# A change to a kernel

A Trainium2 kernel in raw Bass. Each change is traced through the code before it is run; then its result is given, and at the end why.

## The inputs

The reference program's inputs, by name, type and shape:

~~~text
L0_attn_x: float32 [4, 1024, 256]
L0_attn_q_w: float32 [256, 256]
L0_attn_k_w: float32 [256, 256]
L0_attn_v_w: float32 [256, 256]
L0_attn_q_b: float32 [256]
L0_attn_k_b: float32 [256]
L0_attn_v_b: float32 [256]
L0_attn_out_w: float32 [256, 256]
L0_attn_out_b: float32 [256]
L0_ffn_ln1_w: float32 [256]
L0_ffn_ln2_w: float32 [256]
L0_ffn_Wq: float32 [256, 256]
L0_ffn_Wk: float32 [256, 256]
L0_ffn_Wv: float32 [256, 256]
L0_ffn_Wo: float32 [256, 256]
L0_ffn_A: float32 [256, 16]
L0_ffn_B: float32 [16, 1024]
L0_ffn_W_in_base: float32 [1024, 256]
L0_ffn_W_up_base: float32 [1024, 256]
L0_ffn_W_down: float32 [256, 1024]
~~~

## The kernel

This version passes the check below. Parts that the changes do not touch are left out, as marked.

~~~python
from collections import namedtuple
from contextlib import ExitStack
import numpy as np
import concourse.bass as bass
from concourse import mybir
F32 = mybir.dt.float32
BF16 = mybir.dt.bfloat16
F32R = mybir.dt.float32r
ALU = mybir.AluOpType
ACT = mybir.ActivationFunctionType
AX = mybir.AxisListType
P = 128
B, S, D = 4, 1024, 256
H, HD = 16, 16
# ... lines 15 to 19 left out
CT = CH // P
HALVES = S // CH
GH = 4
GROUPS = B * H // GH
GD = GH * HD
NG = H // GH
ST = S // P
VW = 32
PARTS = 3
HALF = P // 2
# ... lines 30 to 35 left out
SLOTS = 2 * STACKS
# ... lines 37 to 50 left out
    def sb(self, name, shape, dt=F32, ctx=None):
        return (ctx or self.ctx).enter_context(self.nc.sbuf_tensor(name, shape, dt))
    def ps(self, name, shape, ctx, dt=F32):
        return ctx.enter_context(self.nc.psum_tensor(name, shape, dt))
    def sem(self, name):
        return self.ctx.enter_context(self.nc.semaphore(name))
def build(nc, a, out):
    with ExitStack() as ctx:
        p = Program(nc, ctx, a, out)
        p.q_scr = [nc.dram_tensor(f"q_scr{n}", (2, B * D, S), F32, kind="Internal").ap() for n in range(2)]
        p.k_scr = [nc.dram_tensor(f"k_scr{n}", (2, B * D, S), F32, kind="Internal").ap() for n in range(2)]
        p.v_scr = [nc.dram_tensor(f"v_scr{n}", (B * HALVES, P, CT * H * VW), F32, kind="Internal").ap() for n in range(2)]
        p.att_scr = [nc.dram_tensor(f"att_scr{n}", (GROUPS, S, GD), F32, kind="Internal").ap() for n in range(2)]
        p.u_scr = nc.dram_tensor("u_scr", (B * S, D), F32, kind="Internal").ap()
        p.zT_scr = nc.dram_tensor("zT_scr", (D, B * S), F32, kind="Internal").ap()
# ... lines 66 to 72 stand in the diff
        p.ks = [p.sb("k0", K_SHAPE, F32R)]
        p.va = [p.sb(f"v{s}", [P, ST, GH, VW]) for s in range(VSETS)]
# ... lines 75 to 81 stand in the diff
        p.ones_in = p.sem("ones_in")
        p.waits_apart = p.sem("waits_apart")
        with nc.Block() as block:
# ... lines 85 to 99 left out
def constants(p, block):
# ... lines 101 to 103 left out
    def load_x(sp, n):
        lo, hi = x_rows[n]
        sp.dma_start(p.x_all[:, lo // P:hi // P, :], p.a["x"][lo:hi, :].rearrange("(t p) c -> p t c", p=P)).then_inc(p.x_in[n], 16)
    p.load_x = load_x
    p.constants_set, p.ident_made, p.rows_clear = p.sem("constants_set"), p.sem("ident_made"), p.sem("rows_clear")
# ... lines 109 to 115 left out
    def _(pool):
        nc.gpsimd.memset(p.eps[:, 0:1], LN_EPS).then_inc(p.constants_set, 1)
        nc.gpsimd.memset(p.eps[:, 1:2], RMS_EPS).then_inc(p.constants_set, 1)
# ... lines 119 to 125 stand in the diff
                                    pattern=[[-1, P]], channel_multiplier=1).then_inc(made, 1)
        for form, step in ((0, -1), (1, 1)):
            nc.gpsimd.affine_select(out=p.causal[:, form, :], in_=p.causal[:, form, :], compare_op=ALU.is_ge, fill=MASKED, base=0,
                                    pattern=[[step, P]], channel_multiplier=-step).then_inc(shaped, 1)
        clear_rows(p, p.qs[0], p.ks[0], p.rows_clear)
    def place_constants(sp):
        sp.wait_ge(p.rows_clear, 2)
        set_ones(p, sp, p.ks[0], p.ones_in)
        sp.wait_ge(shaped, 3)
        for j in range(2):
            for half in range(2):
                to, of = slice(j * HALF, (j + 1) * HALF), slice(half * HALF, (half + 1) * HALF)
                sp.dma_start(p.pick[to, half, :], p.ident_bf[of, :]).then_inc(p.masks_in, 16)
                for form in range(2):
                    sp.dma_start(p.masks[form][to, half, :], p.causal[of, form, :]).then_inc(p.masks_in, 16)
    p.place_constants = place_constants
def clear_rows(p, q, k, done):
    p.nc.gpsimd.memset(q[:].bitcast(F32).rearrange("p c h t -> p (c h t)"), 0.0).then_inc(done, 1)
    p.nc.gpsimd.memset(k[:].bitcast(F32).rearrange("p h t -> p (h t)"), 0.0).then_inc(done, 1)
def set_ones(p, eng, k, done):
# ... lines 146 to 152 stand in the diff
def rows_in(w):
    return w.rearrange("(k p) n -> p k n", p=P)
def load_qk(p, sp, layer, g, q, k):
    for j in range(len(Q_HALVES)):
        load_part(p, sp, layer, g, q, k, j)
def load_part(p, sp, layer, g, q, k, j):
    s, of = g % SLOTS, min(g, GROUPS - 1)
    base, rows = s % 2 * HALF, slice(of * GD, (of + 1) * GD)
    to = slice(base + j * HD, base + (j + 1) * HD)
    for c in range(HALVES):
        sp.dma_start(q[to, c, :, :].bitcast(F32), p.q_scr[layer][Q_HALVES[j], rows, c * CH:(c + 1) * CH].rearrange("(h d) t -> d h t", d=HD)).then_inc(p.qk_in[layer][s], 16)
    sp.dma_start(k[to, :, :].bitcast(F32), p.k_scr[layer][K_HALVES[j], rows, :].rearrange("(h d) t -> d h t", d=HD)).then_inc(p.qk_in[layer][s], 16)
# ... lines 165 to 170 left out
def load_v(p, sp, layer, g):
    s, (b, hg) = g % VSETS, divmod(g, NG)
    for h in range(HALVES):
        sp.dma_start(p.va[s][:, h * CT:(h + 1) * CT, :, :].rearrange("p t h c -> p t (h c)"),
                     p.v_scr[layer][b * HALVES + h].rearrange("p (t n) -> p t n", t=CT)[:, :, hg * GH * VW:(hg + 1) * GH * VW]).then_inc(p.v_in[layer][s], 16)
def store_v(sp, scr, b, h, vout, stored):
    sp.dma_start(scr[bass.ds(b * HALVES + h, 1), :, :].rearrange("o p n -> p (o n)"), vout[:].rearrange("p t h c -> p (t h c)")).then_inc(stored, 16)
def project_rope(p, block):
    nc, a = p.nc, p.a
    with ExitStack() as ctx:
        def sb(name, shape, dt=F32):
            return p.sb("r_" + name, shape, dt, ctx)
        def sem(name):
            return p.sem("r_" + name)
        NAMES = ("v", "q", "qr", "k", "kr")
        w = sb("w", [P, len(NAMES), KC, D])
        w_half = [sb(f"w_{n}", [P, len(NAMES), KC, D], F32R) for n in ("hi", "lo")]
# ... lines 188 to 196 left out
        xnT = [[sb(f"xnT_{n}{h}", [P, KC, CH], F32R) for n in ("hi", "lo")] for h in range(2)]
# ... lines 198 to 260 left out
        def _(pool):
# ... lines 262 to 270 left out
            for j in range(len(NAMES)):
                pool.wait_ge(hi_made, j + 1)
                nc.gpsimd.tensor_tensor(w_half[1][:, j, :, :], w[:, j, :, :], w_half[0][:, j, :, :].bitcast(F32), ALU.subtract).then_inc(lo_made, 1)
# ... lines 274 to 276 left out
        def _(act):
# ... lines 278 to 291 left out
            def round_turned(b, h):
                act.wait_ge(t_done, chunk(b, h) + 1 + AHEAD)
                nc.scalar.copy(xnT[h][0][:], t_ps[:]).then_inc(hi_done, 1)
            def first_part(b, h, u):
# ... lines 296 to 298 left out
                nc.scalar.copy(parts[u][:, 0, :], t_sum[k][:]).then_inc(part_done[0], 1)
# ... lines 300 to 308 left out
            act.wait_ge(p.constants_set, 6)
# ... lines 310 to 313 left out
            for j in range(len(NAMES)):
                nc.scalar.copy(w_half[0][:, j, :, :], w[:, j, :, :]).then_inc(hi_made, 1)
# ... lines 316 to 319 left out
        def _(dve):
# ... lines 321 to 327 left out
            def invert(b, h):
                n = chunk(b, h)
                dve.wait_ge(sd_done, n + 1)
                nc.vector.reciprocal(rstd[h][:], sd[h][:]).then_inc(rstd_done, 1)
                dve.wait_ge(rstd_done, 2 * n + 1)
                nc.vector.scalar_tensor_tensor(shift[h][:], mv[h][:, :, 0], -1.0, rstd[h][:], ALU.mult, ALU.mult).then_inc(rstd_done, 1)
            def rest_turned(b, h):
                dve.wait_ge(hi_done, chunk(b, h) + 1)
                nc.vector.tensor_tensor(xnT[h][1][:], t_ps[:], xnT[h][0][:].bitcast(F32), ALU.subtract).then_inc(lo_done, 1)
            def turn_by_angle(b, h, u):
# ... lines 338 to 341 left out
                nc.vector.scalar_tensor_tensor(t_cos[k][:], pair_ps[k][:, 0, :], bias[:, j, m:m + 1], cos[:, cols],
                                               ALU.add, ALU.mult).then_inc(cos_done, 1)
                nc.vector.scalar_tensor_tensor(t_sin[k][:], pair_ps[k][:, 1, :], bias[:, j + 1, m:m + 1], sin[:, cols],
                                               ALU.add, ALU.mult).then_inc(sin_done, 1)
            def take_rest(b, h, u):
                k, n = u % 2, unit(b, h, u)
                dve.wait_ge(part_done[0], n + 1)
                nc.vector.tensor_tensor(parts[u][:, 1, :], t_sum[k][:], parts[u][:, 0, :].bitcast(F32), ALU.subtract).then_inc(part_done[1], 1)
# ... lines 350 to 389 left out
        def _(pe):
            def turn(b, h):
# ... lines 392 to 439 left out
def attention(p, block, layer, causal, before, behind):
    nc = p.nc
    va, att_scr, qk_in, v_in = p.va, p.att_scr[layer], p.qk_in[layer], p.v_in[layer]
    with ExitStack() as ctx:
        def sb(name, shape, dt=F32):
            return p.sb(f"a{layer}_" + name, shape, dt, ctx)
        def sem(name):
# ... lines 447 to 465 stand in the diff
        def pair_of(g):
            s = g % SLOTS
            return qs[s // 2], ks[s // 2], s % 2 * HALF
        last_copy = pair_of(GROUPS)
# ... lines 470 to 478 left out
        def pieces_of(g, kt, c):
            lo = first_q(kt, c)
            out = []
            if causal and c * CH + lo == kt * P:
                out.append((kt, 0, GH, lo, lo + P))
                lo += P
            if lo < CH:
                n = heads_a_bank(CH - lo)
                rest = [(kt, h, n, lo, CH) for h in range(0, GH, n)]
                out += [rest[h] for h in (0, 2, 1, 3)] if on_both(g, n) else rest
            return out
        def units_of(c):
            out = []
            for qt in range(c * CT, (c + 1) * CT):
                width = (qt + 1) * P if causal else S
                for lo in range(0, width, SLOT * CH):
                    hi = min(lo + SLOT * CH, width)
                    n = 1 if hi - lo > CH else min(GH, SLOT * heads_a_bank(hi - lo))
                    out += [(qt, h, n, lo, hi) for h in range(0, GH, n)]
            return out
        def ring_of(g, c):
            done_before = (g, 0) if c else (g - 1, 1)
            turned = (g + 1, 0) if c else (g, 1)
            units = units_of(c) if g + 1 < GROUPS else []
            tiles = key_tiles(c)
            columns = [GH * (CH - first_q(kt, c)) for kt in tiles]
            area = [n * (hi - lo) for qt, h, n, lo, hi in units]
            out, done, u = [], 0, 0
            for i, kt in enumerate(tiles):
                here = []
                done += columns[i]
                while u < len(units) and sum(area[:u + 1]) <= done:
                    here.append(("max", *units[u]))
                    u += 1
                if i == 0 and g >= 0 and turned[0] < GROUPS:
                    here.insert(1, ("turn", *turned))
                if i == 1 and done_before[0] >= 0:
                    here.append(("out", *done_before))
                if g == GROUPS - 1:
                    here += [("front", n) for n, at in enumerate(behind.FRONT) if at == (c, i)]
                out.append(here)
            assert u == len(units)
            return out
# ... lines 522 to 541 stand in the diff
        def bank_of(number):
            first = slot(number) * SLOT
            return ring[first // 2][:, first % 2:first % 2 + SLOT, :]
        piece_number, step_number, step_end = {}, {}, {}
        for g, c in halves:
            for kt in key_tiles(c):
                step_number[g, c, kt] = len(step_number)
# ... lines 549 to 574 stand in the diff
                if g == 0:
                    load_qk(p, sp, layer, 3, qs[1], ks[1])
                if g:
# ... lines 578 to 586 left out
                if g == NG + 1:
                    for c in range(HALVES):
                        sp.wait_ge(stored[c], 16 * NG)
                    behind.load_first(sp)
            store(GROUPS - 1, 1)
            for c in range(HALVES):
                sp.wait_ge(stored[c], 16 * GROUPS)
# ... lines 594 to 620 stand in the diff
                        number = front_number[behind.FRONT_ACT]
                        act.wait_ge(ring_full, number + 1)
                        behind.act_in_front(act, bank_of(number))
        @block.vector
        def _(dve):
            def maximum(g, number, qt, h, heads, lo, hi):
# ... lines 627 to 629 left out
                dve.wait_ge(ring_full, number + 1)
# ... lines 631 to 634 left out
                elif heads * width == CH:
                    scores = ps[:, 0, :].rearrange("p (n w) -> p n w", w=width)
                else:
                    scores = ps[:, :, 0:width]
# ... lines 639 to 687 stand in the diff
                for half in (form, 1 - form):
                    cols = slice(half * HALF, P) if form == 0 else slice(0, (half + 1) * HALF)
                    rows, first = slice(base, base + HALF), half == form
# ... lines 691 to 694 left out
            def score(g, number, qt, h, heads, first, end):
# ... lines 696 to 701 left out
                for i in range(heads):
                    for lo in range(first, end, CH):
                        hi = min(end, lo + CH)
                        added = diagonal and not filled and hi == end
                        bank, at = ((lo - first) // CH, 0) if width > CH else (i // in_bank, i % in_bank * width)
# ... lines 707 to 717 stand in the diff
                            mask(ps[:, bank, :].rearrange("p (n w) -> p n w", n=in_bank), base, 0, True)
                        last = nc.tensor.matmul(ps[:, bank, at:at + hi - lo], q[rows, qt // CT, h + i, qt % CT * P:(qt % CT + 1) * P], k[rows, h + i, lo:hi],
                                                start=not filled, stop=i % in_bank == in_bank - 1 if filled else not added)
                        if added:
                            last = mask(ps[:, bank, at + hi - lo - P:at + hi - lo].unsqueeze(1), base, 0, False)
                last.then_inc(ring_full, 1)
            def keys_by_queries(g, c, kt):
                for piece in pieces_of(g, kt, c):
                    _, h, heads, lo, hi = piece
                    n, width = piece_number[g, c, piece], hi - lo
                    diagonal = causal and c * CH + lo == kt * P
                    q, k, base = last_copy if on_both(g, heads) and h >= GH // 2 else pair_of(g)
                    rows = slice(base, base + AROWS)
# ... lines 731 to 737 stand in the diff
                            pe.wait_ge(exp_done, n - SB + 1)
                        if diagonal and i == 0:
                            mask(s_ps[n % SB][:].rearrange("p (n w) -> p n w", n=heads), base, 1, True)
                        ps = s_ps[n % SB][:, i * width:(i + 1) * width]
                        last = nc.tensor.matmul(ps, k[rows, h + i, kt * P:(kt + 1) * P], q[rows, c, h + i, lo:hi],
# ... lines 743 to 754 stand in the diff
            def weigh(g, c, kt, queries=None):
                j, (lo, hi) = step_number[g, c, kt], queries or (first_q(kt, c), CH)
                pe.wait_ge(exp_done, step_end[g, c, kt])
                if kt == 0:
                    if g or c:
                        pe.wait_ge(o_copied, HALVES * g + c)
# ... lines 761 to 767 left out
            def ring_work(g, where, entries):
                for entry in entries:
                    number = ring_number[where, entry]
                    kind, *rest = entry
                    if kind == "max":
                        yield from score(g, number, *rest)
                    elif kind == "turn":
# ... lines 775 to 783 stand in the diff
                        yield 0
                        turn_out(*rest, number)
            def begin(products):
                return [products, next(products, None)]
# ... lines 788 to 835 left out
            pe.wait_ge(p.ones_in, 16 * 2)
# ... lines 837 to 851 left out
        last_bank, last_o = ring[0][:, 0, :], o_ps[:]
        def scored(eng):
# ... lines 854 to 863 stand in the diff
        def last_divide(dve):
            o_t = last_bank.rearrange("p (n c) -> p n c", c=VW)
            dve.wait_ge(ring_full, last_out + 1)
            dve.wait_ge(stored[1], 16 * (GROUPS - 1))
            p.nc.vector.reciprocal(rden[1][:], o_t[:, :, HD]).then_inc(rden_done, 1)
            dve.wait_ge(rden_done, HALVES * GROUPS)
# ... lines 870 to 876 stand in the diff
        def buffers_free(eng):
            for c in range(HALVES):
                eng.wait_ge(stored[c], 16 * GROUPS)
        return Ended(ring_read, pieces_read, buffers_free, scored, last_copy_o, last_turn, last_divide)
def load_attention(sp, scr, b, h, att, loaded):
    for hg in range(NG):
        sp.dma_start(att[:, :, hg * GD:(hg + 1) * GD],
                     scr[bass.ds(b * NG + hg, 1), h * CH:(h + 1) * CH, :].rearrange("o (t p) c -> p (o t) c", p=P)).then_inc(loaded, 16)
def tile_of(x, n):
    return x[:, bass.ds(n, 1), :].rearrange("p o c -> p (o c)")
class ProjectionInputs:
    def __init__(self, p, lasting):
        def sb(name, shape):
            return p.sb("f_" + name, shape, F32, lasting)
# ... lines 891 to 903 left out
        self.loaded, self.scaled = p.sem("f_w_loaded"), p.sem("f_w_scaled")
    def prepare(self, pool):
        nc, a = self.p.nc, self.p.a
        for n, t in self.w.items():
# ... lines 908 to 913 stand in the diff
            for kc in range(KC):
                t = self.w[name][:, kc, :]
# ... lines 916 to 921 stand in the diff
    def load_first(self, sp):
        for h in range(HALVES):
# ... lines 924 to 926 left out
    def front_products(self, pe, n, ps):
# ... lines 928 to 935 left out
        else:
            rows = ps.rearrange("p k (t c) -> p (k t) c", c=D)
            for t in range(CT):
                for kc in range(KC):
                    yield D
# ... lines 941 to 947 stand in the diff
        else:
# ... lines 949 to 955 stand in the diff
            for t in range(CT):
                nc.vector.bn_aggr(self.mv[0][0][:, t, :], self.stats[0][0][:, t, :]).then_inc(self.mv_done[0], 1)
def project_ffn(p, block, inputs, before):
    nc = p.nc
    with ExitStack() as ctx:
        def sb(name, shape, dt=F32):
            return p.sb("f_" + name, shape, dt, ctx)
        def sem(name):
            return p.sem("f_" + name)
# ... lines 965 to 1056 left out
        def _(act):
# ... lines 1058 to 1071 left out
            def front_copy(b, h):
                act.wait_ge(att_turned, chunk(b, h) + 1 + AHEAD)
                nc.scalar.copy(attT[h][:], attT_ps[:]).then_inc(attT_done, 1)
            def split(b, h, i):
                k, n = i % 2, unit(b, h, i)
                act.wait_ge(parts_free[i], 16 * (chunk(b, h) + 1))
                act.wait_ge(unit_done, n + 1)
                nc.scalar.copy(parts[i][:, 0, :], unit_ps[k][:]).then_inc(part_done[0], 1)
            def step(b, h, norms, front):
                act.wait_ge(zT_free[h], 16 * (b + 1))
                act.wait_ge(z_turned, chunk(b, h) + 1 + AHEAD)
                nc.scalar.copy(zT[h][:], zT_ps[:]).then_inc(zT_done, 1)
# ... lines 1084 to 1108 left out
        def _(dve):
# ... lines 1110 to 1118 left out
            def invert(b, h, j):
                n = chunk(b, h)
                dve.wait_ge(sd_done[j], n + 1)
                nc.vector.reciprocal(rstd[j][h][:], sd[j][h][:]).then_inc(rstd_done[j], 1)
            def take_y(b, h):
# ... lines 1124 to 1126 left out
                nc.vector.tensor_tensor(y[h][:], row_ps[:], obias[:].unsqueeze(1).broadcast_to([P, CT, D]), ALU.add).then_inc(y_done, 1)
                dve.wait_ge(y_done, n + 2)
                moments(b, h, 0, lambda tile, t: y[h][:, t, :], None)
            def norm_y(b, h):
# ... lines 1131 to 1133 left out
                for t in range(CT):
                    nc.vector.tensor_scalar(yn[h][:, t, :], y[h][:, t, :], mv[0][h][:, t, 0:1], rstd[0][h][:, t:t + 1],
                                            ALU.subtract, ALU.mult).then_inc(yn_done, 1)
            def norm_x1(b, h):
# ... lines 1138 to 1140 left out
                nc.vector.tensor_tensor(scaled[h][:], mv[1][h][:, :, 1], rstd[1][h][:], ALU.mult).then_inc(scaled_done, 1)
                dve.wait_ge(scaled_done, n + 1)
                nc.vector.tensor_tensor(square[h][:], scaled[h][:], rstd[1][h][:], ALU.mult).then_inc(square_done, 1)
                dve.wait_ge(u_free[h], 16 * (b + 1))
                for t in range(CT):
                    nc.vector.tensor_scalar(u[h][:, t, :], tile_of(p.x_all, n * CT + t), mv[1][h][:, t, 0:1],
                                            rstd[1][h][:, t:t + 1], ALU.subtract, ALU.mult).then_inc(u_done, 1)
            def take_rest(b, h, i):
                k, n = i % 2, unit(b, h, i)
                dve.wait_ge(part_done[0], n + 1)
                nc.vector.tensor_tensor(parts[i][:, 1, :], unit_ps[k][:], parts[i][:, 0, :].bitcast(F32), ALU.subtract).then_inc(part_done[1], 1)
            def step(b, h, norms, front):
# ... lines 1153 to 1158 left out
                nc.vector.tensor_copy(vout[h][:, :, :, 0:HD], row_ps[:].rearrange("p t (h c) -> p t h c", c=HD)).then_inc(v_copied, 1)
# ... lines 1160 to 1183 left out
        def _(pe):
            def turn(ps, src, done):
# ... lines 1186 to 1188 left out
                last.then_inc(done, 1)
# ... lines 1190 to 1193 left out
            def by_tokens(srcT, weight, done):
# ... lines 1195 to 1198 left out
                last.then_inc(done, 1)
# ... lines 1200 to 1246 left out
class FfnWeights:
    def __init__(self, p, lasting, passing):
        def sb(name, shape, dt=F32, ctx=lasting):
            return p.sb("g_" + name, shape, dt, ctx)
        self.p = p
        shapes = {"gate": [P, KC, F], "up": [P, KC, F], "down": [P, FC, D], "a": [P, KC, P]}
        self.hi = {n: sb(f"hi_{n}", shape, F32R) for n, shape in shapes.items()}
        self.lo = {n: sb(f"lo_{n}", shape, F32R) for n, shape in shapes.items()}
# ... lines 1255 to 1261 left out
        self.whole = sb("whole", [P, KC * F])
# ... lines 1263 to 1274 left out
        self.loaded, self.stepped = p.sem("g_w_loaded"), p.sem("g_w_stepped")
# ... lines 1276 to 1278 left out
    def prepare(self, pool):
        nc, a, whole = self.p.nc, self.p.a, self.whole
        def step(instruction):
            self.steps += 1
            instruction.then_inc(self.stepped, 1)
            pool.wait_ge(self.stepped, self.steps)
# ... lines 1285 to 1299 stand in the diff
        self.split(step, "a", whole[:, 0:KC * P])
# ... lines 1301 to 1313 stand in the diff
    FRONT_ACT = 3
    def front_products(self, pe, n, ps):
        nc = self.p.nc
# ... lines 1317 to 1328 left out
        else:
            for kc in range(KC):
                yield CH
                last = nc.tensor.matmul(ps[:, 0, :], self.woa[:, kc, :], self.attT[:, kc, :], start=kc == 0, stop=kc == KC - 1)
# ... lines 1333 to 1339 stand in the diff
        elif n <= KC:
            self.ready(dve)
# ... lines 1342 to 1348 stand in the diff
        nc.vector.tensor_copy(parts, mod).then_inc(self.modh_first, 1)
        dve.wait_ge(self.modh_first, n + 1)
        nc.vector.tensor_tensor(mod, mod, parts, ALU.subtract).then_inc(self.modh_second, 1)
# ... lines 1352 to 1355 left out
        nc.vector.tensor_tensor(parts[Q3, :], mod[Q3, :], mid[Q3, :], ALU.subtract).then_inc(self.modh_packed, 1)
# ... lines 1357 to 1365 left out
    def split(self, step, name, whole):
        hi, lo = (t[name][:].rearrange("p k n -> p (k n)") for t in (self.hi, self.lo))
        step(self.p.nc.gpsimd.tensor_copy(hi, whole))
        step(self.p.nc.gpsimd.tensor_tensor(lo, whole, hi.bitcast(F32), ALU.subtract))
    def products(self, name):
        hi, lo = self.hi[name], self.lo[name]
        return ((hi, 0), (hi, 1), (lo, 0))
def feed_forward(p, block, w, before):
    nc = p.nc
    with ExitStack() as ctx:
        def sb(name, shape, dt=F32):
            return p.sb("g_" + name, shape, dt, ctx)
        def sem(name):
            return p.sem("g_" + name)
        v_set = [t[:].rearrange("p t h c -> p (t h c)") for t in p.va]
        zT = [[sb(f"zT_{n}{h}", [P, KC, CH], F32R) for n in ("hi", "lo")] for h in range(2)]
# ... lines 1382 to 1439 left out
        def _(pool):
            def z_lo(b, h):
                pool.wait_ge(z_hi_done, chunk(b, h) + 1)
                nc.gpsimd.tensor_tensor(zT[h][1][:], whole_zT[h], zT[h][0][:].bitcast(F32), ALU.subtract).then_inc(z_lo_done, 1)
            def step(this, following):
                b, h = this
                for f in range(FC):
# ... lines 1447 to 1449 left out
                    nc.gpsimd.tensor_tensor(hidden[1][:, f, :], product[f % 2], hidden[0][:, f, :].bitcast(F32), ALU.subtract).then_inc(hidden_done, 1)
# ... lines 1451 to 1459 left out
        def _(act):
            def z_hi(b, h):
                act.wait_ge(chunk_in[h], 16 * C_LOADS * (b + 1))
                nc.scalar.copy(zT[h][0][:], whole_zT[h]).then_inc(z_hi_done, 1)
# ... lines 1464 to 1468 left out
            def round_hidden(b, h, f):
# ... lines 1470 to 1473 left out
                nc.scalar.copy(hidden[0][:, f, :], product[f % 2]).then_inc(hi_done, 1)
            def turned(b, h):
                act.wait_ge(t_done, chunk(b, h) + 1)
                nc.scalar.copy(attT, t_ps[:]).then_inc(attT_done, 1)
# ... lines 1478 to 1499 left out
        def _(dve):
            def modulate(b, h):
                n = chunk(b, h)
                dve.wait_ge(mod_done, n + 1)
                nc.vector.scalar_tensor_tensor(mod, mod, MOD_SCALE, t_ps[:, 1, :], ALU.mult, ALU.mult).then_inc(modh_done, 1)
                dve.wait_ge(modh_done, n + 2)
                w.pack(dve, n, h)
            def step(this, following):
                b, h = this
                c = chunk(b, h)
                for f in range(FC):
# ... lines 1511 to 1514 left out
                    nc.vector.tensor_tensor(product[f % 2], silu[f % 2], up_ps[f % 2][:], ALU.mult).then_inc(product_done, 1)
# ... lines 1516 to 1532 left out
                for t in range(CT):
                    nc.vector.tensor_scalar(m[:, t, :], m[:, t, :], mv[:, t, 0:1], rstd[:, t:t + 1], ALU.subtract, ALU.mult).then_inc(mn_done, 1)
# ... lines 1535 to 1547 left out
        def _(pe):
            def turn(b, h):
# ... lines 1550 to 1606 left out
def constant_arrays():
# ... lines 1608 to 1614 left out
    turned = np.arange(D) // HD * HD + (np.arange(D) % HD + half) % HD
# ... lines 1616 to 1622 left out
def kernel(**inputs):
# ... lines 1624 to 1631 left out
    cos, sin, turned = constant_arrays()
# ... lines 1633 to 1655 left out
~~~

## The check

Each version is built for the chip and then run in the instruction-level simulator with its race detector on. The run must end, and the outputs must be finite and agree with the reference within bounds. A version can fail by a data race, a semaphore race, a deadlock, NaN or inf, wrong values, a read of memory that it has not written, or a refusal by the build. The simulator fills memory that was never written with NaN and refuses most reads of bytes that still belong to an earlier tile.

## Change 1, to the kernel above

~~~diff
--- before.py
+++ after.py
@@ -66,7 +66,7 @@
         p.ident = p.sb("ident", [P, P])
         p.pick = p.sb("pick", [P, 2, P], BF16)
         p.masks = [p.sb(f"mask{n}", [P, 2, P], BF16) for n in range(2)]
-        p.ones = p.sb("ones", [2, HALF])
+        p.minus = p.sb("minus", [2, HALF])
         p.eps = p.sb("eps", [P, 2])
         p.x_all = p.sb("x_all", [P, B * ST, D])
         p.qs = [p.sb("q0", Q_SHAPE, F32R)]
@@ -75,7 +75,7 @@
         p.qk_in = [[p.sem(f"qk_in{n}_{s}") for s in range(SLOTS)] for n in range(2)]
         p.v_in = [[p.sem(f"v_in{n}_{s}") for s in range(VSETS)] for n in range(2)]
         p.row_max = [p.sb(f"rmax{j}", [P, HALVES, GH, CT]) for j in range(2)]
-        p.neg_max = [p.sb(f"negmax{c}", [GH * CT, 2, P], F32R) for c in range(HALVES)]
+        p.max_parts = [p.sb(f"maxparts{c}", [GH * CT, 2, P], F32R) for c in range(HALVES)]
         p.o_sb = [p.sb(f"o{c}", [P, CH]) for c in range(HALVES)]
         p.rden = [p.sb(f"rden{c}", [P, CT * GH]) for c in range(HALVES)]
         p.o_out = [p.sb(f"oout{c}", [P, CT * GH, HD]) for c in range(HALVES)]
@@ -119,7 +119,7 @@
         nc.gpsimd.memset(p.ident[:], 0.0).then_inc(p.constants_set, 1)
         nc.gpsimd.memset(p.ident_bf[:], 0.0).then_inc(p.constants_set, 1)
         nc.gpsimd.memset(p.causal[:], 0.0).then_inc(p.constants_set, 1)
-        nc.gpsimd.memset(p.ones[:], 1.0).then_inc(p.constants_set, 1)
+        nc.gpsimd.memset(p.minus[:], -1.0).then_inc(p.constants_set, 1)
         pool.wait_ge(p.constants_set, 6)
         for m, made in ((p.ident, p.ident_made), (p.ident_bf, shaped)):
             nc.gpsimd.affine_select(out=m[:], in_=m[:], compare_op=ALU.not_equal, fill=1.0, base=0,
@@ -146,7 +146,7 @@
     for j in range(2):
         rows = slice(j * HALF + SROWS, j * HALF + AROWS)
         eng.dma_start(k[rows, :, :].bitcast(F32).rearrange("o h (r c) -> o (h r) c", c=HALF),
-                      p.ones[:].unsqueeze(1).broadcast_to([2, 2 * GH * ST, HALF])).then_inc(done, 16)
+                      p.minus[:].unsqueeze(1).broadcast_to([2, 2 * GH * ST, HALF])).then_inc(done, 16)
 def wait_apart(p, eng, sem, value):
     eng.wait_ge(sem, value)
     eng.sem_inc(p.waits_apart, 1)
@@ -447,19 +447,19 @@
             return p.sem(f"a{layer}_" + name)
         qs, ks = ([first, sb(n, shape, F32R)] for n, first, shape in (("q", p.qs[0], Q_SHAPE), ("k", p.ks[0], K_SHAPE)))
         probs = [sb(f"p{j}", [P, GH, CH]) for j in range(2)]
-        row_max, neg_max, o_sb, rden, o_out = p.row_max, p.neg_max, p.o_sb, p.rden, p.o_out
+        row_max, max_parts, o_sb, rden, o_out = p.row_max, p.max_parts, p.o_sb, p.rden, p.o_out
         ring = [p.ps(f"a{layer}_ring{j}", [P, 2, CH], ctx) for j in range(2)]
         SLOT = 1 if causal else 2
         RING = 4 // SLOT
         rest_max = sb("rest_max", [P, GH, CT]) if causal else None
         s_ps = [p.ps(f"a{layer}_s{j}", [P, CH], ctx) for j in range(3)]
         o_ps = p.ps(f"a{layer}_o_ps", [P, CH], ctx)
-        rows_clear = sem("rows_clear")
         ring_full, ring_free = sem("ring_full"), sem("ring_free")
         rest_done = sem("rest_done") if causal else None
-        neg_hi_done, neg_in = sem("neg_hi_done"), [sem(f"neg_in{c}") for c in range(HALVES)]
+        split_done, placed = sem("split_done"), [sem(f"placed{c}") for c in range(HALVES)]
         s_full, exp_done, pv_done = sem("s_full"), sem("exp_done"), sem("pv_done")
-        o_copied, rden_done, ones_in = sem("o_copied"), sem("rden_done"), sem("ones_in")
+        o_copied, divided, rden_done = sem("o_copied"), sem("divided"), sem("rden_done")
+        turned_free = sem("turned_free")
         stored = [sem(f"stored{c}") for c in range(HALVES)]
         LOADS = 3 * len(Q_HALVES)
         SB = len(s_ps)
@@ -522,20 +522,23 @@
         halves = [(g, c) for g in range(GROUPS) for c in range(HALVES)]
         first_ring = [("max", *u) for u in units_of(0)] + [("max", *u) for u in units_of(1)]
         first_ring.insert(len(units_of(0)) + 1, ("turn", 0, 0))
-        ring_number, ring_end, turn_after = {}, {}, {}
-        n_ring = 0
-        for entry in first_ring:
-            ring_number[-1, entry] = n_ring
-            n_ring += 1
-        turn_after[0, 0], turn_after[0, 1] = len(units_of(0)), n_ring
-        for g, c in halves:
-            for here in ring_of(g, c):
-                for entry in here:
-                    ring_number[(g, c), entry] = n_ring
-                    n_ring += 1
+        ring_number, turn_after = {}, {}
+        read = []
+        taken = copied = 0
+        for where in [-1] + halves:
+            for entry in first_ring if where == -1 else sum(ring_of(*where), []):
+                ring_number[where, entry] = len(read)
+                if entry[0] in ("turn", "out"):
+                    copied += 1
+                    read.append((turned_free, copied))
+                else:
+                    taken += 1
+                    read.append((ring_free, taken))
                     if entry[0] == "max":
-                        turn_after[g + 1, c] = n_ring
-        last_out = n_ring
+                        c = entry[1] // CT
+                        turn_after[0 if where == -1 else where[0] + 1, c] = taken
+        last_out = len(read)
+        read.append((ring_free, taken + 1))
         front_number = {entry[1]: n for (where, entry), n in ring_number.items() if entry[0] == "front"}
         def slot(number):
             return (number - last_out) % RING
@@ -549,26 +552,32 @@
                 for piece in pieces_of(g, kt, c):
                     piece_number[g, c, piece] = len(piece_number)
                 step_end[g, c, kt] = len(piece_number)
+        def turn_number(g, c):
+            where = -1 if (g, c) == halves[0] else (g - 1, 1) if c == 0 else (g, 0)
+            return ring_number[where, ("turn", g, c)]
+        def out_number(g, c):
+            return ring_number[(g + 1, 0) if c else (g, 1), ("out", g, c)]
         def steps_until(g, c):
             return step_number[g, c, key_tiles(c)[-1]] + 1
         @block.sync
         def _(sp):
             def place_max(g, c):
-                where = (-1, ("turn", g, c)) if (-1, ("turn", g, c)) in ring_number else ((g - 1, 1) if c == 0 else (g, 0), ("turn", g, c))
-                sp.wait_ge(ring_free, ring_number[where] + 1)
+                sp.wait_ge(split_done, 2 * (HALVES * g + c + 1))
                 for q, _, base in [pair_of(g)] + ([last_copy] if g == GROUPS - 1 else []):
                     for j in range(2):
                         sp.dma_start(q[base + SROWS + j:base + SROWS + j + 1, c, :, :].bitcast(F32).rearrange("o h (t q) -> o (h t) q", q=P),
-                                     neg_max[c][:, j, :].bitcast(F32)).then_inc(neg_in[c], 16)
+                                     max_parts[c][:, j, :].bitcast(F32)).then_inc(placed[c], 16)
             def store(g, c):
-                at = ((g + 1, 0) if c else (g, 1), ("out", g, c))
-                sp.wait_ge(ring_free, (ring_number[at] if at in ring_number else last_out) + 1)
+                if (g, c) != halves[-1]:
+                    sp.wait_ge(divided, HALVES * g + c + 1)
+                else:
+                    sp.wait_ge(*read[last_out])
                 sp.dma_start(att_scr[g, c * CH:(c + 1) * CH, :].rearrange("(t p) c -> p t c", p=P),
                              o_out[c][:].rearrange("p (t h) c -> p t (h c)", h=GH)).then_inc(stored[c], 16)
             place_max(0, 0)
             before.buffers(sp)
-            sp.wait_ge(rows_clear, 2)
-            set_ones(p, sp, ks[1], ones_in)
+            sp.wait_ge(p.rows_clear, 2 * (layer + 2))
+            set_ones(p, sp, ks[1], p.ones_in)
             load_qk(p, sp, layer, 2, qs[1], ks[1])
             for g in range(GROUPS):
                 place_max(g, 1)
@@ -594,27 +603,67 @@
         @block.gpsimd
         def _(pool):
             before.buffers(pool)
-            clear_rows(p, qs[1], ks[1], rows_clear)
-            behind.prepare(pool)
+            def split(g, c):
+                whole, hi, lo = max_parts[c][:, 1, :].bitcast(F32), max_parts[c][:, 0, :], max_parts[c][:, 1, :]
+                n = 2 * (HALVES * g + c)
+                pool.wait_ge(*read[turn_number(g, c)])
+                nc.gpsimd.tensor_copy(hi, whole).then_inc(split_done, 1)
+                pool.wait_ge(split_done, n + 1)
+                nc.gpsimd.tensor_tensor(lo, whole, hi.bitcast(F32), ALU.subtract).then_inc(split_done, 1)
+            def divide(g, c):
+                o_t = o_sb[c][:].rearrange("p (n c) -> p n c", c=VW)
+                pool.wait_ge(rden_done, HALVES * g + c + 1)
+                if g:
+                    pool.wait_ge(stored[c], 16 * g)
+                nc.gpsimd.tensor_tensor(o_out[c][:], o_t[:, :, 0:HD], rden[c][:].unsqueeze(2).to_broadcast([P, CT * GH, HD]),
+                                        ALU.mult).then_inc(divided, 1)
+            clear_rows(p, qs[1], ks[1], p.rows_clear)
+            split(0, 0)
+            portions = behind.prepare(pool)
+            for g, c in halves:
+                for kind, *of in sum(ring_of(g, c), []):
+                    if kind == "turn":
+                        split(*of)
+                    elif kind == "out":
+                        divide(*of)
+                if c:
+                    next(portions, None)
+            assert next(portions, None) is None
         @block.scalar
         def _(act):
-            def exps(g, c, kt):
+            def exps(g, c, kt, between=None):
                 j = step_number[g, c, kt]
                 if j >= 2:
                     act.wait_ge(pv_done, j - 1)
-                for piece in pieces_of(g, kt, c):
+                for i, piece in enumerate(pieces_of(g, kt, c)):
                     _, h, heads, lo, hi = piece
                     n = piece_number[g, c, piece]
                     act.wait_ge(s_full, n + 1)
                     nc.scalar.activation(probs[j % 2][:, h:h + heads, lo:hi], s_ps[n % SB][:, 0:heads * (hi - lo)].rearrange("p (n w) -> p n w", n=heads),
                                          ACT.Exp, scale=SCALE).then_inc(exp_done, 1)
+                    if between and i == between[0]:
+                        copy_turned(*between[1:])
+            def copy_turned(kind, g, c):
+                number = turn_number(g, c) if kind == "turn" else out_number(g, c)
+                act.wait_ge(ring_full, number + 1)
+                if kind == "turn":
+                    if g:
+                        act.wait_ge(placed[c], 32 * g)
+                    nc.scalar.copy(max_parts[c][:, 1, :].bitcast(F32), bank_of(number)[0:GH * CT, 0, 0:P]).then_inc(turned_free, 1)
+                else:
+                    nc.scalar.copy(o_sb[c][:], bank_of(number)[:, 0, :]).then_inc(turned_free, 1)
             def copy_o(g, c):
                 act.wait_ge(pv_done, steps_until(g, c))
+                if g:
+                    act.wait_ge(divided, HALVES * (g - 1) + c + 1)
                 nc.scalar.copy(o_sb[c][:], o_ps[:]).then_inc(o_copied, 1)
             before.buffers(act)
+            copy_turned("turn", 0, 0)
             for g, c in halves:
+                turned = {entry[0]: entry for here in ring_of(g, c) for entry in here if entry[0] in ("turn", "out")}
                 for i, kt in enumerate(key_tiles(c)):
-                    exps(g, c, kt)
+                    exps(g, c, kt, (2, *turned["turn"]) if i == 0 and "turn" in turned else
+                         (0, *turned["out"]) if i == 2 and "out" in turned else None)
                     if i == 0 and (g or c):
                         copy_o(*((g, 0) if c else (g - 1, 1)))
                     if g == GROUPS - 1 and behind.FRONT_ACT is not None and behind.FRONT[behind.FRONT_ACT] == (c, i):
@@ -639,49 +688,37 @@
                 if causal and (qt, h, heads, lo, hi) == units_of(1)[-1]:
                     nc.vector.tensor_reduce(out, scores, AX.X, ALU.max).then_inc(rest_done, 1)
                     dve.wait_ge(rest_done, g + 1)
-                    dve.wait_ge(ring_free, number)
+                    dve.wait_ge(ring_free, read[number][1] - 1)
                     both = row_max[g % 2][:, 1, :, :]
                     nc.vector.tensor_tensor(both, both, rest_max[:], ALU.max).then_inc(ring_free, 1)
                 else:
                     nc.vector.tensor_reduce(out, scores, AX.X, ALU.max).then_inc(ring_free, 1)
-            def negate(g, c, number):
-                ps = bank_of(number)[0:GH * CT, 0, 0:P]
-                dve.wait_ge(ring_full, number + 1)
+            def invert(g, c):
+                o_t = o_sb[c][:].rearrange("p (n c) -> p n c", c=VW)
+                dve.wait_ge(*read[out_number(g, c)])
                 if g:
-                    dve.wait_ge(neg_in[c], 32 * g)
-                nc.vector.tensor_scalar(neg_max[c][:, 0, :], ps, -1.0, None, ALU.mult).then_inc(neg_hi_done, 1)
-                dve.wait_ge(neg_hi_done, HALVES * g + c + 1)
-                nc.vector.scalar_tensor_tensor(neg_max[c][:, 1, :], ps, -1.0, neg_max[c][:, 0, :].bitcast(F32),
-                                               ALU.mult, ALU.subtract).then_inc(ring_free, 1)
-            def divide(g, c, number):
-                o_t = bank_of(number)[:, 0, :].rearrange("p (n c) -> p n c", c=VW)
-                dve.wait_ge(ring_full, number + 1)
-                if g:
-                    dve.wait_ge(stored[c], 16 * g)
+                    dve.wait_ge(divided, HALVES * (g - 1) + c + 1)
                 nc.vector.reciprocal(rden[c][:], o_t[:, :, HD]).then_inc(rden_done, 1)
-                dve.wait_ge(rden_done, HALVES * g + c + 1)
-                nc.vector.tensor_tensor(o_out[c][:], o_t[:, :, 0:HD], rden[c][:].unsqueeze(2).to_broadcast([P, CT * GH, HD]),
-                                        ALU.mult).then_inc(ring_free, 1)
             def take(g, where, entry):
                 number = ring_number[where, entry]
                 kind, *rest = entry
                 if kind == "max":
                     maximum(g, number, *rest)
-                elif kind == "turn":
-                    negate(*rest, number)
-                elif kind == "front":
+                else:
                     dve.wait_ge(ring_full, number + 1)
                     if number == front_number[0]:
                         dve.wait_ge(pv_done, steps_until(GROUPS - 2, 1))
-                    behind.take_front(dve, *rest, bank_of(number), ring_free, number)
-                else:
-                    divide(*rest, number)
+                    behind.take_front(dve, *rest, bank_of(number), ring_free, read[number][1] - 1)
             for entry in first_ring:
-                take(0, -1, entry)
+                if entry[0] == "max":
+                    take(0, -1, entry)
             for g, c in halves:
-                for here in ring_of(g, c):
+                for i, here in enumerate(ring_of(g, c)):
+                    if i == 3 and (g or c):
+                        invert(*((g, 0) if c else (g - 1, 1)))
                     for entry in here:
-                        take(g + 1, (g, c), entry)
+                        if entry[0] in ("max", "front"):
+                            take(g + 1, (g, c), entry)
         @block.tensor
         def _(pe):
             def mask(ps, base, form, opens):
@@ -707,11 +744,11 @@
                         yield hi - lo
                         if qt == h == i == lo == 0:
                             if g == 2:
-                                pe.wait_ge(ones_in, 16 * 2)
+                                pe.wait_ge(p.ones_in, 16 * 2 * (layer + 2))
                             pe.wait_ge(qk_in[g % SLOTS], 16 * LOADS * (g // SLOTS + 1))
                         if i == 0 and lo == first:
                             if number >= RING:
-                                pe.wait_ge(ring_free, number - RING + 1)
+                                pe.wait_ge(*read[number - RING])
                             else:
                                 before.ring(pe, slot(number) * SLOT // 2)
                         if filled and i % in_bank == 0:
@@ -731,7 +768,7 @@
                     for i in range(heads):
                         yield width
                         if kt == 0 and i == 0 and piece == pieces_of(g, kt, c)[0]:
-                            pe.wait_ge(neg_in[c], 32 * (g + 1 if g < GROUPS - 1 else g + 2))
+                            pe.wait_ge(placed[c], 32 * (g + 1 if g < GROUPS - 1 else g + 2))
                             if g == GROUPS - 1 and c == 0:
                                 pe.wait_ge(qk_in[GROUPS % SLOTS], 16 * LOADS * (GROUPS // SLOTS + 1))
                         if i == 0 and n >= SB:
@@ -743,12 +780,13 @@
                                                 start=not diagonal, stop=not diagonal or i == heads - 1)
                     last.then_inc(s_full, 1)
             def turn_max(g, c, number):
-                pe.wait_ge(ring_free, max(turn_after[g, c], number - RING + 1))
+                pe.wait_ge(ring_free, turn_after[g, c])
+                pe.wait_ge(*read[number - RING])
                 nc.tensor.transpose(bank_of(number)[0:GH * CT, 0, 0:P], row_max[g % 2][:, c, :, :].rearrange("p h t -> p (h t)"),
                                     p.ident[:]).then_inc(ring_full, 1)
             def turn_out(g, c, number):
                 pe.wait_ge(o_copied, HALVES * g + c + 1)
-                pe.wait_ge(ring_free, number - RING + 1)
+                pe.wait_ge(*read[number - RING])
                 for t in range(CT):
                     last = nc.tensor.transpose(bank_of(number)[:, 0, t * P:(t + 1) * P], o_sb[c][:, t * P:(t + 1) * P], p.ident[:])
                 last.then_inc(ring_full, 1)
@@ -775,9 +813,9 @@
                         yield 0
                         turn_max(*rest, number)
                     elif kind == "front":
-                        pe.wait_ge(ring_free, number - RING + 1)
+                        pe.wait_ge(*read[number - RING])
                         if rest[0]:
-                            pe.wait_ge(ring_free, front_number[rest[0] - 1] + 1)
+                            pe.wait_ge(*read[front_number[rest[0] - 1]])
                         last = yield from behind.front_products(pe, *rest, bank_of(number))
                         last.then_inc(ring_full, 1)
                     else:
@@ -854,10 +892,11 @@
             eng.wait_ge(s_full, len(piece_number))
         def last_copy_o(act):
             act.wait_ge(pv_done, steps_until(GROUPS - 1, 1))
+            act.wait_ge(divided, HALVES * (GROUPS - 1))
             p.nc.scalar.copy(o_sb[1][:], last_o).then_inc(o_copied, 1)
         def last_turn(pe):
             pe.wait_ge(o_copied, HALVES * GROUPS)
-            pe.wait_ge(ring_free, last_out - RING + 1)
+            pe.wait_ge(*read[last_out - RING])
             for t in range(CT):
                 last = p.nc.tensor.transpose(last_bank[:, t * P:(t + 1) * P], o_sb[1][:, t * P:(t + 1) * P], p.ident[:])
             last.then_inc(ring_full, 1)
@@ -870,7 +909,8 @@
             p.nc.vector.tensor_tensor(o_out[1][:], o_t[:, :, 0:HD], rden[1][:].unsqueeze(2).to_broadcast([P, CT * GH, HD]),
                                       ALU.mult).then_inc(ring_free, 1)
         def ring_read(pe, j):
-            pe.wait_ge(ring_free, last_out if j else last_out + 1)
+            for number in range(last_out - RING + 1, last_out if j else last_out + 1):
+                pe.wait_ge(*read[number])
         def pieces_read(pe):
             pe.wait_ge(exp_done, len(piece_number))
             pe.wait_ge(o_copied, len(halves))
@@ -908,6 +948,7 @@
             pool.dma_start(t[:], rows_in(a["w_" + n])).then_inc(self.loaded, 16)
         pool.dma_start(self.ln1[:], a["ln1"]).then_inc(self.loaded, 16)
         pool.dma_start(self.obias[:], a["out_bias"]).then_inc(self.loaded, 16)
+        yield
         pool.wait_ge(self.loaded, 16 * 6)
         done = 0
         for name in ("q2", "k2", "v2"):
@@ -916,6 +957,7 @@
                 nc.gpsimd.tensor_scalar(t, t, self.ln1[:, kc:kc + 1], None, ALU.mult).then_inc(self.scaled, 1)
                 done += 1
                 pool.wait_ge(self.scaled, done)
+            yield
     def ready(self, eng):
         eng.wait_ge(self.loaded, 16 * 6)
         eng.wait_ge(self.scaled, 3 * KC)
@@ -941,7 +983,7 @@
                     last = nc.tensor.matmul(rows[:, t, :], self.attT[0][:, kc, t * P:(t + 1) * P], self.w["out"][:, kc, :],
                                             start=kc == 0, stop=kc == KC - 1)
         return last
-    def take_front(self, dve, n, ps, ring_free, number):
+    def take_front(self, dve, n, ps, ring_free, taken):
         nc = self.p.nc
         if n == 0:
             nc.vector.tensor_copy(self.attT[0][:], ps).then_inc(ring_free, 1)
@@ -949,7 +991,7 @@
             self.ready(dve)
             rows = ps.rearrange("p k (t c) -> p (k t) c", c=D)
             nc.vector.tensor_tensor(self.y[0][:], rows, self.obias[:].unsqueeze(1).broadcast_to([P, CT, D]), ALU.add).then_inc(ring_free, 1)
-            dve.wait_ge(ring_free, number + 1)
+            dve.wait_ge(ring_free, taken + 1)
             for t in range(CT):
                 nc.vector.bn_stats(self.stats[0][0][:, t, :], self.y[0][:, t, :]).then_inc(self.stats_done[0], 1)
             dve.wait_ge(self.stats_done[0], CT)
@@ -1285,15 +1327,17 @@
         loads = [(self.o[:], rows_in(a["w_o"])), (self.a_in[:], rows_in(a["a"])), (self.ln2[:], a["ln2"]), (self.masks[:], a["b_masks"])]
         for t, src in loads:
             pool.dma_start(t, src).then_inc(self.loaded, 16)
-        pool.wait_ge(self.loaded, 16 * len(loads))
         for j, n in enumerate(("gate", "up", "down")):
             src = rows_in(a["w_" + n])
             pool.dma_start(whole[:].rearrange("p (k n) -> p k n", k=src.shape[1]), src).then_inc(self.loaded, 16)
+            yield
             pool.wait_ge(self.loaded, 16 * (len(loads) + j + 1))
             if n != "down":
                 for kc in range(KC):
                     step(nc.gpsimd.tensor_scalar(whole[:, kc * F:(kc + 1) * F], whole[:, kc * F:(kc + 1) * F], self.ln2[:, kc:kc + 1], None, ALU.mult))
+                yield
             self.split(step, n, whole[:])
+        yield
         step(nc.gpsimd.tensor_copy(self.a[:], self.a_in[:].unsqueeze(2).broadcast_to([P, KC, REPS, R])))
         for kc in range(KC):
             step(nc.gpsimd.tensor_scalar(whole[:, kc * P:(kc + 1) * P], self.a[:, kc, :, :].rearrange("p r c -> p (r c)"), self.ln2[:, kc:kc + 1], None, ALU.mult))
@@ -1301,13 +1345,16 @@
         rep, rest, part = whole[:, 0:F], whole[:, F:2 * F], self.b_part
         for j in range(REPS):
             pool.dma_start(rep[j * R:(j + 1) * R, :], a["b"]).then_inc(self.loaded, 16)
+        yield
         pool.wait_ge(self.loaded, 16 * (len(loads) + 3 + REPS))
         step(nc.gpsimd.tensor_copy(part[0], rep))
         step(nc.gpsimd.tensor_tensor(rest, rep, part[0], ALU.subtract))
         step(nc.gpsimd.tensor_copy(part[1], rest))
         step(nc.gpsimd.tensor_tensor(part[2], rest, part[1], ALU.subtract))
+        yield
         for j in range(PARTS):
             step(nc.gpsimd.tensor_scalar(part[j], part[j], self.masks[:, j:j + 1], None, ALU.mult))
+        yield
         step(nc.gpsimd.tensor_tensor(part[0], part[0], part[1], ALU.add))
         step(nc.gpsimd.tensor_tensor(self.b[:], part[0], part[2], ALU.add))
     FRONT = ((0, 0), (0, 2), (0, 3), (1, 3))
@@ -1333,7 +1380,7 @@
         return last
     def act_in_front(self, act, ps):
         self.p.nc.scalar.activation(self.mod, ps[:, 0, :], ACT.Tanh).then_inc(self.mod_done, 1)
-    def take_front(self, dve, n, ps, ring_free, number):
+    def take_front(self, dve, n, ps, ring_free, taken):
         nc = self.p.nc
         if n == 0:
             nc.vector.tensor_copy(self.woa.rearrange("p k n -> p (k n)"), ps[:, 0, 0:KC * P]).then_inc(ring_free, 1)
@@ -1342,7 +1389,7 @@
             nc.vector.tensor_copy(self.attT[:, n - 1, :], ps[:, 0, :]).then_inc(ring_free, 1)
         else:
             dve.wait_ge(self.mod_done, 1)
-            dve.wait_ge(ring_free, number)
+            dve.wait_ge(ring_free, taken)
             dve.sem_inc(ring_free, 1)
     def pack(self, dve, n, h):
         nc, parts, mod, mid = self.p.nc, self.modh_parts[h], self.mod, self.modh_mid
~~~

### Trace

1. Hunks in order, no judgement.
 - `ones` of +1 becomes `minus` of -1; `neg_max` becomes `max_parts`, same shape and dtype.
 - Attention drops the local `rows_clear` and `ones_in` and uses `p.rows_clear` and `p.ones_in` with layer-dependent counts.
 - `split_done`, `placed`, `divided` and `turned_free` are new semaphores.
 - Ring accounting: `read[number]` is a (semaphore, count) pair. Max and front entries count `ring_free`; turn and out entries count `turned_free`.
 - SP: `place_max` waits `split_done`; `store` waits `divided`.
 - Pool gains `split` and `divide`, and takes `prepare` as a generator.
 - ACT gains `copy_turned`; DVE loses `negate` and `divide` and gains `invert`.
 - PE waits on `*read[...]`.
 - The tail functions, `take_front` and both `prepare` bodies follow.

2. Sign. Before, q rows held -max and k rows held 1. Now q rows hold the hi and lo of +max, and k rows hold -1. The product is -(hi+lo) either way. The memset of `p.minus` still gives the sixth `constants_set` increment. Values hold.

3. Shared counts. Constants raise `p.rows_clear` to 2, layer 0 to 4 and layer 1 to 6; SP waits `2 * (layer + 2)`, so 4 and 6. `set_ones` adds 32 each time: 32, 64, 96; PE at g == 2 waits 64 and 96, each the full total issued by then.
 Can PE's `wait_ge(p.ones_in, 16 * 2)` be met by a mix of two sets in layer 0? SP issues the second set after `place_max(0, 0)`, which needs `split_done` 2, thus the ACT copy, thus PE's turn (0,0). The wait stands ahead of the left-out lines 837 to 851; if those hold PE's main loop, it precedes that turn and no mix is possible. That position is not wholly printed.

4. Ring numbers. With causal off, SLOT = 2 and RING = 2: `units_of(c)` has 4 x 4 = 16 entries, so turn (0,0) is number 17. With causal on, RING = 4 and units_of(0) has 1+2+4+4 = 11 entries, so that turn is number 12. No `read[number - RING]` in a turn is negative. `turn_after` takes c from `entry[1] // CT`: qt 0..3 gives 0, 4..7 gives 1, and `taken` is the DVE count after the last max. DVE alone raises `ring_free`, ACT alone `turned_free`. `last_out` appends `taken + 1`, matched by `last_divide`.

5. Is ACT's order the numbering order? In a half the turn stands in tile 0 and the out in tile 1. ACT copies the turn after piece index 2 of tile 0 and the out after piece 0 of tile 2. Causal (kt 0, c 0) has one diagonal piece and four of width 384, so index 2 exists; other first tiles have four pieces. Causal c = 0 has four key tiles, enough for `i == 2`, and for DVE's `i == 3`. Orders agree.

6. `max_parts` chain, g = 0, 1, 15. ACT waits `ring_full` and `placed[c]` at 32*g, then writes half 1. Pool waits `turned_free`, copies hi into half 0, waits `split_done` n+1, and subtracts in place into half 1. SP waits `2 * (HALVES * g + c + 1)`: for (0,0) 2, (1,0) 6, (15,1) 64. Pool's order is split (0,0), (0,1), (1,0), so the counts agree. The last group places four DMAs: 15*32 + 64 = 544 = 32*17, which PE waits for. Pool touches SBUF only, as the Trainium skill's PSUM page demands; ACT reads the bank.

7. `o_sb`, `rden`, `o_out`. ACT writes `o_sb[c]` from `o_ps`, PE transposes it, and ACT overwrites it after `ring_full` of the out, so PE has finished reading. DVE inverts after `turned_free`; Pool multiplies after `rden_done`. The next `copy_o` waits `divided` at HALVES*(g-1)+c+1, and so does the next `invert`. Pool waits `stored[c]` 16*g before rewriting `o_out`. `last_copy_o` waits 30, which is (14,1). `last_divide` waits `stored[1]` 240, whose store waited on `divided` (14,1), so `rden[1]` is free. There are 31 inverts plus one, giving `rden_done` 32. Nothing is left open here.

8. Does DVE's `row_max` rewrite still follow PE's turn, now that `negate` is gone? A later maximum waits `ring_full` above the turn's number, and the tensor engine page states that matmuls complete in program order. The causal merge waits `read[number][1] - 1`, all earlier DVE reads. Ordered.

9. Bank reuse. PE waits for exactly the entry RING before in the same slot. `ring_read` covers the last RING numbers. Fronts wait on the previous front's pair, and `take_front` receives `read[number][1] - 1`; its `taken + 1` is its own increment. No two engines meet in a bank.

10. `prepare`. Projection has 1 + 3 = 4 yields and needs five calls. Ffn has 2+2+1, then one each after the down split, the rep loads, the parts and the masks: 9, so ten calls. Sixteen come. The closing assert cannot tell a yield from the end, but nothing remains. The dropped 64-count wait is covered by 16*5, which is everything issued by then. Fronts run only at g = 15.

11. Deadlock. ACT stops after exp index 2 of tile 0 until the turn lands. With SB = 3, PE can still issue index 5; index 6 needs exp 3. With causal off, tile 1 is indices 4 to 7, and the turn follows one max of 1024 columns, so PE must reach the turn no later than just after index 5. The mixing of products with ring work is left out, so this margin cannot be counted.
 For the out: noncausal tile 2's second max waits on the out, which needs only tile 2 piece 0 and the weighing of tile 0. DVE's `invert` at tile 3 has consumed tiles 0 to 2 first. No cycle shows in the printed lines. In the last half, front n = 2 waits on the turn copied at tile 0, also reachable.

12. Weighing. No printed line breaks an order, and all the counts agree. The riskiest new access is ACT's overwrite of `o_sb[c]` while it serves as transpose input and divide input; `act.wait_ge(ring_full, number + 1)` and the `divided` wait in `copy_o` close it. The remaining doubt is a hang at the turn copy in step 11, which rests on unseen interleaving. A pass is forecast, with D the likeliest alternative.

Verdict before the run: it passes the check (chance of passing: 72 in 100).

### Result

The version passed the check. It also gave the right result on a Trainium2 chip.

## Why change 1 passed

A near version failed with a data race:

~~~text
RaceCondition: Single-core race (core 0)
WRITE(o1) without proper synchronization with prior op READ(o1) which is DVE instruction #737, but this WRITE is only synchronized with DVE instructions through #736.
Prior Instruction I-5623 : DVE Reciprocal wait:S[a0_divided]>=28 out=[dt.float32@rden1_set:[[16, 128], [1, 16]]] in=[dt.float32@o1_set+16:[[512, 128], [32, 16]]]  update:S[a0_rden_done]++1
Current Instruction I-12707 : ACT TensorCopy wait:S[a0_pv_done]>=256 out=[dt.float32@o1_set:[[512, 128], [1, 512]]] in=[dt.float32@a0_o_ps_set:[[512, 128], [1, 512]]]  update:S[a0_o_copied]++1
~~~

From that version to this one:

~~~diff
--- before.py
+++ after.py
@@ -893,4 +893,5 @@
         def last_copy_o(act):
             act.wait_ge(pv_done, steps_until(GROUPS - 1, 1))
+            act.wait_ge(divided, HALVES * (GROUPS - 1))
             p.nc.scalar.copy(o_sb[1][:], last_o).then_inc(o_copied, 1)
         def last_turn(pe):
~~~

The place where this could most easily break is the tail. `invert` and `divide` now read `o_sb[c]`, where the old DVE code read the ring bank. In the kernel before the change only PE read `o_sb`, so `pv_done`, which PE raises after its transpose, was enough for the last copy. After the change DVE's reciprocal and Pool's multiply read it late, at their own pace.

`copy_o` guards the regular overwrites with `act.wait_ge(divided, HALVES * (g - 1) + c + 1)`. The last overwrite stands apart in `last_copy_o` and needs `act.wait_ge(divided, HALVES * (GROUPS - 1))`, which is 30, the count after `divide(14, 1)`. Pool multiplies only after `rden_done` reaches 30, so both readers have finished.

The near version lacks that line alone. Its message names a DVE Reciprocal waiting for `divided` >= 28 and reading `o1`, which is `invert(14, 1)`, and an ACT TensorCopy into `o1` that waits only for `pv_done` >= 256. ACT was ordered after DVE #736, one instruction short of the read, #737. Pool's multiply reads other columns, `o_t[:, :, 0:HD]`, that the same copy overwrites, but the message does not name it.

The deciding rule comes from the code and the message: an overwrite must be ordered, here by waits, after every earlier reader of the bytes it overwrites, on each engine.

The trace in hindsight. The forecast was right, and step 7 decided it: "`last_copy_o` waits 30, which is (14,1)" recounts as 2*15, and this is the wait that the near version lacks. Step 12 names the right overwrite but quotes the `copy_o` guard, not the tail one.

Step 9 is too broad in "`ring_read` covers the last RING numbers": for a nonzero `j` the range ends before `last_out`, so it covers RING - 1. Step 11's "the turn follows one max of 1024 columns" fails for `g == GROUPS - 1`, where `units` is empty and the turn stands first. Step 11 also puts front n = 2 in the last half, but the printed `FRONT = ((0, 0), (0, 2), (0, 3), (1, 3))` has it at (0, 3), in the half before the last.

The pass settles, for this build, the doubts about the hang in step 11 and the `ones_in` mix in step 3. Both rested on left-out lines, as did the counts using `heads_a_bank` and `key_tiles`.

To carry over. When a change moves reads from a PSUM bank to an SBUF copy of it, list each write of that copy, including the one in the separately written tail, and check that each waits for the last reader on every engine.
